# A change to a kernel

A Trainium2 kernel in Tile. Each change is traced through the code before it is run; then its result is given, and at the end why.

## The inputs

From the reference program:

~~~python
kernel_name = 'mk_macaron_d1_jaxref_r8_fc1be9'
def setup_inputs(seed: int=0):
    np.random.seed(seed)
    _w = jnp.asarray
    def _L0_attn_setup():
        import jax, jax.numpy as jnp
        import numpy as np
        import math
        D_MODEL = 128
        N_HEADS = 16
        D_HEAD = D_MODEL // N_HEADS
        BLOCK = 256
        ROPE_BASE = 10000.0
        B, N = (2, 256)
        HEAD_TYPES = np.arange(N_HEADS) % 4
        PI_BITS = (HEAD_TYPES >> 1 & 1).astype(np.float32)
        E_BITS = (HEAD_TYPES & 1).astype(np.float32)
        def _rotate(t, cos, sin):
            t1 = t[..., 0::2]
            t2 = t[..., 1::2]
            r1 = t1 * cos - t2 * sin
            r2 = t1 * sin + t2 * cos
            return jnp.stack([r1, r2], axis=-1).reshape(t.shape)
        key = jax.random.key(seed)
        k1, k2, k3 = jax.random.split(key, 3)
        x = jax.random.normal(k1, (B, N, D_MODEL), dtype=jnp.float32)
        w_qkv = jax.random.normal(k2, (D_MODEL, 3 * D_MODEL), dtype=jnp.float32) * D_MODEL ** (-0.5)
        w_o = jax.random.normal(k3, (D_MODEL, D_MODEL), dtype=jnp.float32) * D_MODEL ** (-0.5)
        log_xi = jnp.full((N_HEADS,), math.log(BLOCK / 8.0), dtype=jnp.float32)
        return {'x': x, 'w_qkv': w_qkv, 'w_o': w_o, 'log_xi': log_xi}
    _L0_attn_in = _L0_attn_setup()
    def _L0_ffn_setup():
        import jax, jax.numpy as jnp
        import numpy as np
        D_MODEL = 128
        D_FF = 512
        NUM_EXPERTS = 8
        TOP_K = 2
        BATCH = 4
        SEQ = 256
        key = jax.random.key(seed)
        ks = jax.random.split(key, 8)
        s = 0.02
        x = jax.random.normal(ks[0], (BATCH, SEQ, D_MODEL), dtype=jnp.float32)
        router_w = jax.random.normal(ks[1], (D_MODEL, NUM_EXPERTS), dtype=jnp.float32) * s
        router_b = jnp.zeros((NUM_EXPERTS,), dtype=jnp.float32)
        W1 = jax.random.normal(ks[2], (NUM_EXPERTS, D_MODEL, D_FF), dtype=jnp.float32) * s
        b1 = jnp.zeros((NUM_EXPERTS, D_FF), dtype=jnp.float32)
        W2 = jax.random.normal(ks[3], (NUM_EXPERTS, D_FF, D_MODEL), dtype=jnp.float32) * s
        b2 = jnp.zeros((NUM_EXPERTS, D_MODEL), dtype=jnp.float32)
        return {'x': x, 'router_w': router_w, 'router_b': router_b, 'W1': W1, 'b1': b1, 'W2': W2, 'b2': b2}
    _L0_ffn_in = _L0_ffn_setup()
    _d = {'L0_attn_x': _L0_attn_in['x'], 'L0_attn_w_qkv': _L0_attn_in['w_qkv'], 'L0_attn_w_o': _L0_attn_in['w_o'], 'L0_attn_log_xi': _L0_attn_in['log_xi'], 'L0_ffn_router_w': _L0_ffn_in['router_w'], 'L0_ffn_router_b': _L0_ffn_in['router_b'], 'L0_ffn_W1': _L0_ffn_in['W1'], 'L0_ffn_b1': _L0_ffn_in['b1'], 'L0_ffn_W2': _L0_ffn_in['W2'], 'L0_ffn_b2': _L0_ffn_in['b2']}
    _x0 = _d['L0_attn_x']
    _d['L0_attn_x'] = jax.random.normal(jax.random.fold_in(jax.random.key(seed), 1), (8, 512, 128), dtype=_x0.dtype)
    del _x0
    return _d
~~~

## The kernel

This version passes the check below. Parts that the changes do not touch are left out, as marked.

~~~python
from collections import deque
from contextlib import ExitStack, contextmanager
from functools import partial
import concourse.bass as bass
import concourse.tile as tile
from concourse import mybir
from concourse.bass import ts
from concourse.masks import make_causal_mask, make_identity, make_lower_triangular
from concourse._compat import with_exitstack
FP = mybir.dt.float32
BF = mybir.dt.bfloat16
I32 = mybir.dt.int32
# ... lines 13 to 15 left out
PSUM = bass.MemoryType.PSUM
SP = mybir.EngineType.SP
P = 128
B, N, D = 8, 512, 128
T = N // P
H, DH = 16, 8
G = H // 4
SLOT = 32
E, FF = 8, 512
C = FF // P
LN_EPS = 1e-5
MASKED = -1e30
COL_POS = 8
COL_MAX = 9
# ... lines 30 to 37 stand in the diff
    w = {}
    rw_sb = const.tile([P, E], FP, name=f"rw_{names}")
    nc.scalar.dma_start(rw_sb, aps["router_w"])
    rb_sb = const.tile([P, E], FP, name=f"rb_{names}")
# ... lines 42 to 59 left out
    xi_sb = const.tile([P, H], FP, name=f"xi_{names}")
    nc.scalar.dma_start(xi_sb, aps["log_xi"].partition_broadcast(P))
    ident = const.tile([P, P], FP, name=f"ident_{names}")
    make_identity(nc, ident)
    sel = const.tile([E, E, P], FP, name=f"sel_{names}")
    nc.gpsimd.memset(sel, 1.0)
    nc.gpsimd.affine_select(
        out=sel, in_=sel, compare_op=ALU.is_equal, fill=0.0, base=0,
        pattern=[[-1, E], [0, P]], channel_multiplier=1,
    )
    before = const.tile([P, E, E], FP, name=f"before_{names}")
# ... lines 71 to 87 left out
class General:
    def __init__(self, tc, ctx, aps, names, nb):
        self.tc, self.nc, self.names, self.nb = tc, tc.nc, names, nb
        nc = self.nc
        def pool(name, bufs, **kw):
            return ctx.enter_context(tc.tile_pool(name=f"{name}_{names}", bufs=bufs, **kw))
        self.const = pool("const", 1)
        self.xp = pool("xp", 3)
        self.xo = pool("xo", 2)
        self.p1 = pool("p1", 1)
        self.p2 = pool("p2", 2)
        self.p3 = pool("p3", 3)
        self.small = pool("small", 2)
        self.ps_big = pool("ps_big", 2, space=PSUM)
        self.ps_y = pool("ps_y", 1, space=PSUM)
        self.ps_o = pool("ps_o", 1, space=PSUM)
        self.ps_t = pool("ps_t", 2, space=PSUM)
        self.__dict__.update(common_constants(nc, self.const, aps, names))
        const = self.const
        b1T = const.tile([P, E * C], FP, name=f"b1T_{names}")
        b1_ps = self.ps_t.tile([P, 512], FP, tag="tr", name=f"b1ps_{names}")
        nc.tensor.transpose(b1_ps[:, : E * C], self.b1_sb, self.ident[: E * C, : E * C])
        nc.vector.tensor_copy(b1T, b1_ps[:, : E * C])
        self.b1T = b1T
        self.causal = const.tile([P, P], FP, name=f"causal_{names}")
        make_causal_mask(nc, self.causal, mask_val=MASKED)
        self.causal_T = const.tile([P, P], FP, name=f"causalT_{names}")
        make_lower_triangular(nc, self.causal_T, val=MASKED, diag=False)
        self.qpads, self.kpads, self.vpads = [], [], []
        for i in range(nb):
            q_ = const.tile([P, T, H, SLOT], FP, name=f"qpad_{i}_{names}")
            k_ = const.tile([P, T, H, SLOT], FP, name=f"kpad_{i}_{names}")
            v_ = const.tile([P, T, H, SLOT], FP, name=f"vpad_{i}_{names}")
            for t_ in (q_, k_, v_):
                nc.gpsimd.memset(t_, 0.0)
            for t in range(T):
                nc.gpsimd.tensor_copy(q_[:, t, :, COL_POS], self.decay)
            nc.vector.tensor_copy(
                k_[:, :, :, COL_POS], self.pos_sb.unsqueeze(2).to_broadcast([P, T, H])
            )
            nc.gpsimd.memset(k_[:, :, :, COL_MAX], 1.0)
            nc.gpsimd.memset(v_[:, :, :, DH], 1.0)
            self.qpads.append(q_)
            self.kpads.append(k_)
            self.vpads.append(v_)
    def layernorm_T(self, xt, key):
        nc, small = self.nc, self.small
        stats = small.tile([P, T, 6], FP, tag="stats", name=f"stats_{key}")
        mv = small.tile([P, T, 2], FP, tag="mv", name=f"mv_{key}")
# ... lines 137 to 142 left out
        rstd = small.tile([P, T], FP, tag="rstd", name=f"rstd_{key}")
        nc.gpsimd.tensor_tensor(rstd, var, self.neg_half, ALU.pow)
        xn = self.p2.tile([P, T, D], FP, tag="xn", name=f"xn_{key}")
# ... lines 146 to 150 left out
        tp = self.ps_t.tile([P, N], FP, tag="tr", name=f"xnT_ps_{key}")
# ... lines 152 to 156 left out
    def router(self, xnT, key):
        nc, small = self.nc, self.small
# ... lines 159 to 191 left out
        gates = small.tile([P, T, E], FP, tag="gates", name=f"gates_{key}")
# ... lines 193 to 280 left out
    def slots_T(self, pad, g, dst_name, tag, copy):
        tp = self.ps_t.tile([P, N], FP, tag="tr", name=f"{dst_name}_ps")
# ... lines 283 to 288 left out
        dst = self.p2.tile([P, N], FP, tag=tag, name=dst_name)
        copy(dst, tp)
        return dst
    def scores_shifted(self, key, g, i, o):
# ... lines 293 to 316 left out
        for kt in range(T):
            n = N - kt * P
            for pr in range(2):
# ... lines 320 to 332 left out
                ee = self.p3.tile([P, 2, N], FP, tag="ee", name=f"ee_{key}_{g}_{kt}_{pr}")
# ... lines 334 to 341 left out
    def attention(self, xt, dst, key, i):
# ... lines 343 to 345 left out
        for g in range(G):
# ... lines 347 to 357 left out
            nc.vector.tensor_tensor(
                o_tok[:, :, ts(g, 32)].rearrange("p t (h d) -> p t h d", d=DH),
                op[:, :, :, :DH], rec.unsqueeze(3).to_broadcast([P, T, 4, DH]), ALU.mult,
            )
        tp = self.ps_t.tile([P, N], FP, tag="tr", name=f"aT_ps_{key}")
        for t in range(T):
            nc.tensor.transpose(tp[:, ts(t, P)], o_tok[:, t, :], self.ident)
        aT = self.p2.tile([P, N], FP, tag="oT", name=f"aT_{key}")
        nc.scalar.copy(aT, tp)
        pp = self.ps_t.tile([P, T, D], FP, tag="tr", name=f"proj_ps_{key}")
        for t in range(T):
            nc.tensor.matmul(
                pp[:, t, :], aT[:, ts(t, P)], self.wo_sb, start=True, stop=True
            )
        nc.vector.tensor_tensor(dst, pp, xt, ALU.add)
def general_path(tc, aps):
    with ExitStack() as ctx:
        s = General(tc, ctx, aps, "gen", 1)
        nc = tc.nc
        with tc.For_i(0, B, 1) as b:
            xt = s.xp.tile([P, T, D], FP, tag="x", name="x_gen")
            nc.sync.dma_start(xt, aps["x"][bass.ds(b, 1)].rearrange("o (t p) d -> p (o t) d", p=P))
            x1 = s.xo.tile([P, T, D], FP, tag="x1", name="x1_gen")
            s.ffn(xt, x1, "gf")
            x2 = s.xo.tile([P, T, D], FP, tag="x2", name="x2_gen")
            s.attention(x1, x2, "ga", 0)
            x3 = s.xo.tile([P, T, D], FP, tag="x3", name="x3_gen")
            s.ffn(x2, x3, "gg")
            nc.sync.dma_start(
# ... lines 387 to 394 stand in the diff
        self.parts = [(t, min(3 if cap > 4 * P else 4, self.ct - t))
                      for t in range(0, self.ct, 3 if cap > 4 * P else 4)]
        self.placed = 0
        self.pieces = E * (len(self.parts) * (1 + C) + self.ct) + 1
class InTurn:
    def __init__(self, main):
        self.main = main
    def __getattr__(self, name):
        op = getattr(self.main.nc.gpsimd, name)
        def call(*args, **kw):
            ins = op(*args, **kw)
            self.main.in_turn(ins.ins)
            if name == "indirect_dma_start":
                self.main.behind_mark(ins.ins)
            return ins
        return call
class Main:
    def __init__(self, tc, ctx, aps):
        self.tc, self.nc, self.aps = tc, tc.nc, aps
        nc = self.nc
        def pool(name, bufs, **kw):
            return ctx.enter_context(tc.tile_pool(name=name, bufs=bufs, **kw))
        self.const = pool("const", 1)
        self.p1 = pool("p1", 1)
        self.p2 = pool("p2", 2)
        self.p3 = pool("p3", 6)
        self.small = pool("small", 2)
        self.fp = pool("fp", 2)
        self.yp = pool("yp", 6)
        self.evac, self.phase, self.turn = "act", 0, (None, [])
        self.pool = InTurn(self)
        self.jobs, self.mark = deque(), None
        self.adds, self.unit = deque(), 0
        const = self.const
        self.x = [const.tile([P, T, D], FP, name=f"x_{b}") for b in range(B)]
        def load(name, shape, src, engine=nc.sync):
            t = const.tile(shape, FP, name=name)
            engine.dma_start(t, src)
            return t
# ... lines 434 to 445 stand in the diff
        self.w2_sb = const.tile([P, E, C, D], FP, name="w2_sb")
        self.b2_sb = const.tile([P, E, D], FP, name="b2_sb")
        self.slots()
        b1_sb = load("b1_sb", [E * C, P], aps["b1"].rearrange("e (c p) -> (e c) p", p=P))
        for e in range(4):
# ... lines 451 to 454 left out
            if e == 2:
                self.clear(1)
        self.rope_sb = load("rope_sb", [P, 2, T, DH], aps["rope"])
        pos_sb = load("pos_sb", [P, T], aps["pos"])
        xi_sb = load("xi_sb", [P, H], aps["log_xi"].partition_broadcast(P))
        self.wqkv_sb = const.tile([P, 3 * D], FP, name="wqkv_sb")
        self.wo_sb = const.tile([P, D], FP, name="wo_sb")
        self.loads = deque(partial(self.load_expert, e, up) for e in range(4, E) for up in (True, False))
        self.loads.insert(3, partial(self.load_x, 5))
        self.loads.insert(6, partial(self.load_x, 6))
        self.loads.extend([
# ... lines 466 to 472 stand in the diff
        nc.gpsimd.memset(before, 1.0)
        nc.gpsimd.affine_select(
            out=before, in_=before, compare_op=ALU.is_gt, fill=0.0, base=0,
            pattern=[[1, E], [-1, E]], channel_multiplier=0,
# ... lines 477 to 481 left out
        nc.gpsimd.affine_select(
            out=self.earlier, in_=self.earlier, compare_op=ALU.is_gt, fill=0.0, base=0,
            pattern=[[1, P]], channel_multiplier=-1,
# ... lines 485 to 487 left out
        nc.gpsimd.affine_select(
            out=self.keep, in_=self.keep, compare_op=ALU.is_ge, fill=0.0, base=0,
            pattern=[[1, P]], channel_multiplier=-1,
        )
        self.ones = const.tile([P, P], BF, name="ones")
        nc.gpsimd.memset(self.ones, 1.0)
        self.ones_f = const.tile([P, 1], FP, name="ones_f")
        nc.gpsimd.memset(self.ones_f, 1.0)
# ... lines 496 to 501 stand in the diff
        self.recs = const.tile([P, B, G, T, 4], FP, name="recs")
        self.ops, self.o_tok, self.normal, self.whole = {}, {}, {}, {}
    @contextmanager
    def banks(self, *pools):
        self.phase += 1
        with ExitStack() as ctx:
            for name, bufs in pools:
                setattr(self, f"ps_{name}", ctx.enter_context(
                    self.tc.tile_pool(name=f"ps_{name}_{self.phase}", bufs=bufs, space=PSUM)
                ))
            yield
    def in_turn(self, ins, scatter=False):
        last, scatters = self.turn
        for before in [last] if scatter else [last, *scatters]:
            if before is not None:
                self.tc.add_manual_dep(
                    ins, before.name,
                    mybir.DependencyInfo(
                        mybir.DependencyClass.NoSync, mybir.DependencyReason.DATA
                    ),
                    reason="order of the program",
                )
        self.turn = (last, [*scatters, ins]) if scatter else (ins, [])
    def behind_mark(self, ins):
        if self.mark is not None:
            self.tc.add_manual_dep(
                ins, self.mark.name,
                mybir.DependencyInfo(mybir.DependencyClass.Sync, mybir.DependencyReason.DATA),
                reason="transfers kept apart",
            )
    def enter(self, transfers, urgent, ahead):
        new = [(urgent, transfer) for transfer in transfers]
        if ahead:
            self.jobs.extendleft(reversed(new))
        else:
            self.jobs.extend(new)
    def transfer(self, second=False):
        if self.jobs and (
            not second or len(self.jobs) > 4 or any(urgent for urgent, _ in self.jobs)
        ):
            self.jobs.popleft()[1]()
    def additions(self):
        while self.adds and self.adds[0][0] <= self.unit:
            self.adds.popleft()[1]()
    def bank(self, shape, name):
        return self.ps_m.tile(shape, FP, tag="m", name=name)
    def bias_columns(self):
        nc = self.nc
        self.b1T = self.const.tile([P, E * C], FP, name="b1T")
        b1_ps = self.bank([P, 512], "b1_ps")
        nc.tensor.transpose(b1_ps[:, : E * C], self.b1_sb, self.ident[: E * C, : E * C])
        nc.vector.tensor_copy(self.b1T, b1_ps[:, : E * C])
    def load_x(self, *seqs):
        for b in seqs:
            self.nc.sync.dma_start(self.x[b], self.aps["x"][b].rearrange("(t p) d -> p t d", p=P))
    def load_expert(self, e, up):
        nc, aps = self.nc, self.aps
        if up:
            nc.sync.dma_start(self.w1_sb[:, e, :], aps["w1"][e])
        else:
# ... lines 562 to 568 stand in the diff
        self.nc.sync.dma_start(
# ... lines 570 to 576 stand in the diff
        self.qpad = const.tile([P, T, H, SLOT], FP, name="qpad")
        self.kpad = const.tile([P, T, H, SLOT], FP, name="kpad")
        self.vpads = [const.tile([P, T, H, SLOT], FP, name=f"vpad_{i}") for i in range(2)]
        for t_ in (self.qpad, self.kpad, *self.vpads):
            self.nc.scalar.copy(
                t_.rearrange("p t h s -> p (t h s)"),
                self.zeros[:, 0, 0:1].to_broadcast([P, T * H * SLOT]),
            )
    def attention_constants(self):
        nc, const = self.nc, self.const
        pos_sb, xi_sb = self.pos_sb, self.xi_sb
        nc.scalar.activation(xi_sb, xi_sb, AF.Exp)
        self.rope2 = const.tile([P, 2, T, 2 * DH], FP, name="rope2")
        for j in range(2):
            nc.vector.tensor_copy(
                self.rope2.rearrange("p a t (d two) -> p a t d two", two=2)[..., j], self.rope_sb
            )
        decay = const.tile([P, H], FP, name="decay")
        nc.vector.reciprocal(decay, xi_sb)
        nc.vector.memset(decay.rearrange("p (a two) -> p a two", two=2)[:, :, 0], 0.0)
        ndp = const.tile([P, T, H], FP, name="ndp")
        for t in range(T):
            nc.vector.tensor_scalar(
                ndp[:, t, :], decay, pos_sb[:, t : t + 1], -1.0, ALU.mult, ALU.mult
# ... lines 601 to 604 left out
        nc.vector.tensor_copy(
            self.kpad[:, :, :, COL_POS], pos_sb.unsqueeze(2).to_broadcast([P, T, H])
# ... lines 607 to 610 left out
    def layernorm(self, xt, key):
        nc, small = self.nc, self.small
        stats = small.tile([P, T, 6], FP, tag="stats", name=f"stats_{key}")
        mv = small.tile([P, T, 2], FP, tag="mv", bufs=3, name=f"mv_{key}")
        for t in range(T):
            nc.vector.bn_stats(stats[:, t, :], xt[:, t, :])
        yield
        for t in range(T):
            nc.vector.bn_aggr(mv[:, t, :], stats[:, t, :])
        var = small.tile([P, T], FP, tag="var", bufs=3, name=f"var_{key}")
        nc.vector.tensor_scalar(var, mv[:, :, 1], LN_EPS, None, ALU.add)
# ... lines 622 to 631 stand in the diff
        return xn
    def normalise(self, b):
        self.normal[b] = yield from self.layernorm(self.x[b], f"n{b}")
    def transposed(self, xn, key, copy):
# ... lines 636 to 649 stand in the diff
        g.seen = const.tile([P, E], BF, name=f"seen_{key}")
        return g
    def route(self, g, i, urgent=False, ahead=False, early=False):
        nc, small, tc = self.nc, self.small, self.tc
        b = g.seqs[i]
        key = f"{g.key}_{b}"
        if b in self.normal:
            xn = self.normal.pop(b)
        else:
            xn = yield from self.layernorm(self.x[b], key)
        xnT = self.transposed(xn, key, nc.vector.tensor_copy)
        yield
        lp = self.bank([P, 512], f"lg_ps_{key}")
        for t in range(T):
            nc.tensor.matmul(
                lp[:, ts(t, E)], xnT[:, ts(t, P)], self.rw_sb, start=True, stop=True
            )
        lg = small.tile([P, T, E], FP, tag="lg", name=f"lg_{key}")
        nc.vector.tensor_tensor(
            lg, lp[:, : T * E].rearrange("p (t e) -> p t e", e=E),
            self.rb_sb.unsqueeze(1).to_broadcast([P, T, E]), ALU.add,
        )
        this = lg.unsqueeze(3).to_broadcast([P, T, E, E])
        other = lg.unsqueeze(2).to_broadcast([P, T, E, E])
        gt = small.tile([P, T, E, E], FP, tag="gt", name=f"gt_{key}")
        eq = small.tile([P, T, E, E], FP, tag="eq", name=f"eq_{key}")
        nc.vector.tensor_tensor(gt, other, this, ALU.is_gt)
        nc.vector.tensor_tensor(eq, other, this, ALU.is_equal)
        yield
# ... lines 679 to 682 left out
        rank = small.tile([P, T, E], FP, tag="rank", name=f"rank_{key}")
        nc.vector.tensor_reduce(rank, gt, AX.X, ALU.add)
        mask = small.tile([P, T, E], BF, tag="mask", name=f"mask_{key}")
        nc.vector.tensor_scalar(mask, rank, 2.0, None, ALU.is_lt)
        yield
        if not early:
            yield
# ... lines 690 to 692 left out
        for t in range(T - 1):
            nc.tensor.matmul(
                pos[:, t + 1 :, :], self.ones,
                mask[:, t : t + 1, :].to_broadcast([P, T - 1 - t, E]),
                start=False, stop=(i == 0 and t == T - 2),
            )
        if i > 0:
            nc.tensor.matmul(
                pos, self.ones, g.seen.unsqueeze(1).to_broadcast([P, T, E]),
                start=False, stop=True,
            )
        posb = small.tile([P, T, E], FP, tag="posb", name=f"posb_{key}")
        nc.vector.scalar_tensor_tensor(
            posb, pos, float(E), self.number.unsqueeze(1).to_broadcast([P, T, E]),
            ALU.mult, ALU.add,
        )
        sm = small.tile([P, T, 2, E], FP, tag="sm", name=f"sm_{key}")
        for r in range(2):
            nc.vector.scalar_tensor_tensor(
                sm[:, :, r, :], rank, float(r), posb, ALU.is_equal, ALU.mult
# ... lines 713 to 723 stand in the diff
            self.in_turn(ins, scatter=True)
            self.behind_mark(ins)
            g.placed += 1
        self.enter([partial(scatter, t, r) for t in range(T) for r in range(2)], urgent, ahead)
        with nc.allow_low_precision(reason="counts of at most 32, exact in bf16"):
            by_e = mask.rearrange("p t e -> p e t")
            if i == 0:
                nc.vector.tensor_reduce(g.seen, by_e, AX.X, ALU.add)
            else:
                more = small.tile([P, E], BF, tag="more", name=f"more_{key}")
                nc.vector.tensor_reduce(more, by_e, AX.X, ALU.add)
                nc.vector.tensor_tensor(g.seen, g.seen, more, ALU.add)
        yield
        top = small.tile([P, T], FP, tag="top", name=f"top_{key}")
        nc.vector.tensor_reduce(top, lg, AX.X, ALU.max)
        ex = small.tile([P, T, E], FP, tag="ex", name=f"ex_{key}")
        nc.vector.tensor_tensor(
            ex, lg, top.unsqueeze(2).to_broadcast([P, T, E]), ALU.subtract
        )
        yield
        nc.scalar.activation(ex, ex, AF.Exp)
        yield
        nc.vector.scalar_tensor_tensor(ex, rank, 1.0, ex, ALU.is_equal, ALU.mult)
        e2 = small.tile([P, T], FP, tag="e2", name=f"e2_{key}")
        nc.vector.tensor_reduce(e2, ex, AX.X, ALU.max)
        tot = small.tile([P, T], FP, tag="tot", name=f"tot_{key}")
        nc.vector.tensor_scalar(tot, e2, 1.0, 2.0, ALU.add, ALU.mult)
        nc.vector.reciprocal(g.gates[:, i, :, 0], tot)
        nc.vector.tensor_tensor(g.gates[:, i, :, 1], g.gates[:, i, :, 0], e2, ALU.mult)
        yield
    def close_group(self, g, k):
        assert g.placed == 2 * T * len(g.seqs)
        nc = self.nc
        cp = self.bank([P, 512], f"cnt_ps_{g.key}")
# ... lines 758 to 773 stand in the diff
            def turn(t0, nt):
                n0, n = t0 * rows, nt * rows
# ... lines 776 to 787 stand in the diff
                nc.tensor.matmul(
                    z[:, :n], self.w1_sb[:, e, ts(c, P)], xT[:, n0 : n0 + n],
                    start=True, stop=True,
                )
                bias = self.b1T[:, e * C + c : e * C + c + 1]
                dst = h[:, c, n0 : n0 + n]
                if self.evac == "act":
                    ins = nc.scalar.activation(dst, z[:, :n], AF.Relu, bias=bias)
                else:
                    ins = nc.vector.tensor_scalar(dst, z[:, :n], bias, 0.0, ALU.add, ALU.max)
                self.mark = ins.ins
            return (
                h, [partial(turn, *p) for p in g.parts],
                [partial(wide, *p, c) for p in g.parts for c in range(C)],
            )
        def down(e, h):
            ys = self.fp.tile([P, CT, D], FP, tag="ysb", name=f"ysb_{key}_{e}")
            def out(t):
                y = self.bank([P, D], f"y_{key}_{e}_{t}")
                for c in range(C):
                    nc.tensor.matmul(
                        y[:rows], h[:, c, ts(t, rows)], self.w2_sb[:, e, c, :],
                        start=(c == 0), stop=(c == C - 1),
                    )
                ins = nc.vector.tensor_tensor(
# ... lines 813 to 819 stand in the diff
                    )
            return [partial(out, t) for t in range(g.ct)]
        loaded = [fetch(0), fetch(1)]
        yield
        h, turns, wides = up(0, loaded.pop(0))
        for piece in turns:
            piece()
            yield
        loaded.append(fetch(2))
        downs = []
        for e in range(E):
# ... lines 831 to 835 left out
            last = turns[-1] if turns else None
            for i, piece in enumerate(wides):
                piece()
                yield
                k = -(-len(rest) // (len(wides) - i)) if rest else 0
                for other in rest[:k]:
                    other()
                    if other is last and e + 3 < E:
                        loaded.append(fetch(e + 3))
                    yield
# ... lines 846 to 849 left out
        for piece in downs:
            piece()
            yield
    def combine(self, g, i, dst=None, urgent=False, ahead=False):
        nc = self.nc
        b = g.seqs[i]
        x = self.x[b]
        self.whole[b] = False
        def add(t, yts):
            for r in range(2):
                nc.vector.scalar_tensor_tensor(
                    x[:, t, :], yts[r], g.gates[:, i, t, r : r + 1], x[:, t, :],
                    ALU.mult, ALU.add,
                )
            if t == T - 1:
                self.whole[b] = True
                if dst is not None:
                    nc.sync.dma_start(dst[b].rearrange("(t p) d -> p t d", p=P), x)
        yts = {}
        def gather(t, r):
            yt = self.yp.tile([P, D], FP, tag=f"yt{r}", name=f"yt_{g.key}_{b}_{t}_{r}")
            self.pool.indirect_dma_start(
                out=yt[:, :], out_offset=None, in_=g.ys[: E * g.cap, :],
                in_offset=bass.IndirectOffsetOnAxis(
                    ap=g.back[:, i, t, r : r + 1], axis=0
                ),
            )
            yts[t, r] = yt
            if r == 1:
# ... lines 879 to 884 stand in the diff
        key = f"a{b}"
        assert self.whole[b], b
        xn = yield from self.layernorm(self.x[b], key)
        xnT = self.transposed(xn, key, nc.vector.tensor_copy)
        yield
        qkv = self.p1.tile([P, T, 2 * D], FP, tag="qkv", name=f"qkv_{key}")
        for t in range(T):
            pp = self.bank([P, 512], f"qkv_ps_{key}_{t}")
            nc.tensor.matmul(
                pp[:, : 3 * D], xnT[:, ts(t, P)], self.wqkv_sb, start=True, stop=True
# ... lines 895 to 899 left out
            if t % 2:
                yield
# ... lines 902 to 905 left out
        for j in range(2):
            r.append(self.p1.tile(shape, FP, tag=f"r{j}", name=f"r{j}_{key}"))
            nc.vector.tensor_tensor(
                r[j], turned, self.rope2[:, j].unsqueeze(2).to_broadcast(shape), ALU.mult
# ... lines 910 to 913 left out
        nc.vector.tensor_tensor(turned[..., 1::2], r[1][..., 0::2], r[0][..., 1::2], ALU.add)
# ... lines 915 to 921 left out
    def operands(self, b, g):
        for pad, name, copy in (
            (self.qpad, "qT", self.nc.vector.tensor_copy), (self.kpad, "kT", self.nc.scalar.copy)
        ):
            tp = self.bank([P, N], f"{name}_ps_{b}_{g}")
# ... lines 927 to 932 left out
            dst = self.p2.tile([P, N], FP, tag=name, name=f"{name}_{b}_{g}")
# ... lines 934 to 936 left out
    STEPS = [[(0, 0)], [(1, 0)], [(2, 0), (3, 256)]]
    def scores(self, b, g, s):
        nc = self.nc
        qT, kT = self.ops[b, g, "qT"], self.ops[b, g, "kT"]
        parts = self.STEPS[s]
        width = max(c0 + N - kt * P for kt, c0 in parts)
# ... lines 943 to 950 left out
        ee = self.p2.tile([P, 4, N], FP, tag="ee", name=f"ee_{b}_{g}_{s}")
        for pr in range(2):
            two = slice(2 * pr, 2 * pr + 2)
            nc.scalar.activation(ee[:, two, :width], st[:, two, :width], AF.Exp)
        return ee
    def causal(self, s, ee, pr):
        parts = self.STEPS[s]
        d = ee.rearrange("p h (a c) -> p h a c", c=256)[:, 2 * pr : 2 * pr + 2, : len(parts), :P]
        ins = self.nc.vector.tensor_tensor(
# ... lines 960 to 962 left out
        self.mark = ins.ins
# ... lines 964 to 994 left out
    def finish(self, b):
        nc = self.nc
        tp = self.bank([P, N], f"aT_ps_{b}")
# ... lines 998 to 1054 left out
):
# ... lines 1056 to 1060 left out
    flags = ctx.enter_context(tc.tile_pool(name="flags", bufs=1))
    bad = flags.tile([1, 1], I32, name="bad")
    def run(*streams):
        for s in streams:
            for _ in s:
                pass
    def weave(*streams):
        steps = sorted(
            (a + (b - a) * (j + 0.5) / n, k)
            for k, (_, n, a, b) in enumerate(streams) for j in range(n)
        )
        for _, k in steps:
            next(streams[k][0], None)
        run(*(st[0] for st in streams))
    def take(stream, n):
        for _ in range(n):
            if next(stream, STOP) is STOP:
                return
            yield
    def chain(*streams):
        for s in streams:
            yield from s
    with ExitStack() as main:
        m = Main(tc, main, aps)
        main.enter_context(tc.manual_schedule(engines={
            mybir.EngineType.PE, mybir.EngineType.Activation, mybir.EngineType.DVE,
            mybir.EngineType.SP,
        }))
        f0 = m.open_group([0, 1], 351, 0, "f0")
# ... lines 1090 to 1097 stand in the diff
            for i, b in enumerate(g.seqs):
                place[g.key[0] == "f"][b] = (g, i)
        def close(g):
            m.close_group(g, order.index(g))
# ... lines 1102 to 1105 left out
        def step(*streams):
            for st in streams:
                next(st, None)
        def transfers(n):
            for _ in range(n):
                m.transfer()
# ... lines 1112 to 1114 left out
        first, core, tail, ends = -30, len(units), 118, 135
        due = {}
        def at(u, stream, steps, each=1):
            for k in range(0, steps, each):
                due.setdefault(u + k // each, []).append((stream, min(each, steps - k)))
        def routed(u, g, i, urgent=False, ahead=False):
            r = m.route(g, i, urgent, ahead, u < 0)
            if g is not f1:
                at(u, r, 3)
                u += 3
            at(u, r, 7 if u < 0 else 8)
        def combined(u, g, i, dst=None, urgent=False, ahead=False):
            at(u, m.combine(g, i, dst, urgent, ahead), 1)
# ... lines 1128 to 1132 left out
        def surround(n, att):
# ... lines 1134 to 1144 left out
            fill = now[0] if now else iter(())
            if now:
                now[1] -= quota
            if att:
                ee = m.scores(*units[n])
            last, m.oT = m.oT, None
# ... lines 1151 to 1154 left out
            m.held = (*units[n], ee) if att else None
            m.evac = "dve" if att and n % seq not in (8, 9, 10) else "act"
            run(take(fill, 1 if quota else 0))
            m.evac = "act"
            if att:
                m.causal(units[n][2], ee, 0)
            m.transfer()
            if last is not None:
                m.outputs(*last)
            if att:
                m.causal(units[n][2], ee, 1)
            if not att:
                m.additions()
            work = due.pop(n, [])
            todo = max(quota - 1, 0)
            for k, (stream, steps) in enumerate(work):
                some = todo // (len(work) - k + 1)
                run(take(stream, steps))
                run(take(fill, some))
                todo -= some
            run(take(fill, todo))
            m.additions()
            m.transfer(second=True)
        m.held = m.oT = None
        with m.banks(("m", 8)):
            n = [m.normalise(b) for b in range(5)]
            r = [m.route(f0, 0, early=True), m.route(f0, 1, early=True), m.route(f1, 0, True, early=True)]
            step(n[0], n[0], n[1], n[1], n[0], n[0])
            step(r[0], n[1], n[1], r[0], r[1], r[0], r[0])
            transfers(8)
            step(r[1], r[1], r[1], n[2], n[2])
            transfers(8)
            step(n[3], n[3], n[4], n[4], *[r[0], r[1]] * 3, n[2], n[2])
            step(r[2], r[2], r[2], n[3], n[4], n[3], n[4])
            run(*r[:2], *n)
            m.bias_columns()
            at(first, r[2], 4)
            routed(first + 1, f1, 1, urgent=True)
            routed(first + 3, f1, 2, urgent=True)
            routed(-22, f2, 0, urgent=True)
            combined(-16, f0, 0, urgent=True, ahead=True)
            routed(-14, f2, 1, urgent=True)
            combined(-12, f0, 1, urgent=True)
            routed(-10, f2, 2, urgent=True)
            at(-10, m.project(0), 8)
            for b in range(B):
                u = b * seq
                if b == 2:
                    combined(7, f1, 0, urgent=True, ahead=True)
                elif b > 2:
                    combined(u - (17 if b == 5 else 21), *place[True][b], urgent=b == 5, ahead=b == 5)
                if b > 0:
                    at(u - 10, m.project(b), 8)
                for g in range(G):
                    at(u + g * per - 2, m.operands(b, g), 2)
                at(u + seq + 2, m.finish(b), 2)
                routed(u + seq + 4, *place[False][b], urgent=b in (1, 5, 6, 7), ahead=b == 7)
# ... lines 1212 to 1218 stand in the diff
                if u == first:
                    m.attention_constants()
                for _ in range(min(2, len(m.loads))):
                    m.loads.popleft()()
# ... lines 1223 to 1242 stand in the diff
    )
    with tc.If(flag > 0):
        general_path(tc, aps)
_INS = [
# ... lines 1247 to 1249 left out
def _shape_constants():
# ... lines 1251 to 1255 left out
    table = np.concatenate([table, table], axis=-1).reshape(2, T, P, DH)
    rope = np.ascontiguousarray(table.transpose(2, 0, 1, 3)).astype(np.float32)
    return rope, np.ascontiguousarray(p.reshape(T, P).T)
def kernel(**inputs):
# ... lines 1260 to 1269 left out
    for name, a in given:
        arrays[f"in_{name}_dram"] = a
        args.append(
            nc.dram_tensor(
# ... lines 1274 to 1276 left out
    args.append(nc.dram_tensor("out_0_dram", (B, N, D), FP, kind="ExternalOutput").ap())
# ... lines 1278 to 1281 left out
~~~

## The check

Each version is built for the chip and then run in the instruction-level simulator with its race detector on. The run must end, and the outputs must be finite and agree with the reference within bounds. A version can fail by a data race, a semaphore race, a deadlock, NaN or inf, wrong values, a read of memory that it has not written, or a refusal by the build. The simulator fills memory that was never written with NaN and refuses most reads of bytes that still belong to an earlier tile. Tile gives a tile its slot at its first write; tiles of one tag take their slots in the order in which the code first writes them, while other ready work may be reordered; a deadlock over slots is found when the kernel is built.

## Change 1, to the kernel above

~~~diff
--- before.py
+++ after.py
@@ -30,8 +30,9 @@
 SUM_LIMIT = 2.0**60
 W_LIMIT = 1e15
 LARGEST = 3.4e38
-ROOMS = [(2, 351), (3, 480), (4, 640)]
-CAP = max(cap for _, cap in ROOMS)
+ROOMS = [(2, 351, False), (3, 480, False), (3, 480, False), (4, 640, True), (2, 351, True)]
+CAP = max(cap for _, cap, _ in ROOMS)
+NOWHERE = 1e6
 CT = -(-CAP // P)
 STOP = object()
 def common_constants(nc, const, aps, names):
@@ -387,8 +388,9 @@
                 aps["out"][bass.ds(b, 1)].rearrange("o (t p) d -> p (o t) d", p=P), x3
             )
 class Group:
-    def __init__(self, seqs, cap, key, xs, ys):
+    def __init__(self, seqs, cap, key, xs, ys, tagged):
         self.seqs, self.cap, self.key, self.xs, self.ys = seqs, cap, key, xs, ys
+        self.tagged, self.width = tagged, D + 2 * tagged
         self.ct = -(-cap // P)
         self.rows = cap // self.ct
         assert self.ct * self.rows == cap
@@ -434,12 +436,15 @@
         self.load_x(0, 1)
         self.rw_sb = load("rw_sb", [P, E], aps["router_w"], nc.scalar)
         self.rb_sb = load("rb_sb", [P, E], aps["router_b"].partition_broadcast(P), nc.scalar)
-        zeros = self.zeros = const.tile([P, CT, D], FP, name="zeros")
-        nc.vector.memset(zeros, 0.0)
+        zeros = self.zeros = const.tile([P, CT, D + 2], FP, name="zeros")
+        nc.vector.memset(zeros[:, :, :D], 0.0)
+        nc.vector.memset(zeros[:, :, D:], NOWHERE)
         self.xs, self.ys = [], []
-        for i, (n, cap) in enumerate(ROOMS):
-            self.xs.append(self.tc.dram_tile([E * n * N, D], FP, name=f"xs_{i}"))
-            self.ys.append(self.tc.dram_tile([E * cap, D], FP, name=f"ys_{i}"))
+        for i, (n, cap, tagged) in enumerate(ROOMS):
+            self.xs.append(self.tc.dram_tile([E * n * N, D + 2 * tagged], FP, name=f"xs_{i}"))
+            self.ys.append(self.tc.dram_tile(
+                [2 * n * N * tagged + E * cap, D], FP, name=f"ys_{i}"
+            ))
         self.clear(0)
         self.load_x(2)
         self.w1_sb = const.tile([P, E, FF], FP, name="w1_sb")
@@ -466,7 +471,8 @@
             partial(nc.sync.dma_start, self.wqkv_sb, aps["w_qkv"]), partial(self.load_x, 7),
             partial(nc.sync.dma_start, self.wo_sb, aps["w_o"]),
         ])
-        self.loads.extend(partial(self.clear, 2, t) for t in range(CT))
+        self.loads.extend(partial(self.clear, 2, t) for t in range(4))
+        self.later = deque(partial(self.clear, i, t) for i, n in ((3, 5), (4, 3)) for t in range(n))
         self.ident = ident = const.tile([P, P], FP, name="ident")
         make_identity(nc, ident)
         self.before = before = const.tile([P, E, E], FP, name="before")
@@ -496,6 +502,16 @@
         self.number = const.tile([P, E], FP, name="number")
         nc.gpsimd.iota(self.number, [[1, E]], base=0, channel_multiplier=0,
                        allow_small_or_imprecise_dtypes=True)
+        self.place = const.tile([P, T], FP, name="place")
+        nc.gpsimd.iota(self.place, [[2 * P, T]], base=0, channel_multiplier=2,
+                       allow_small_or_imprecise_dtypes=True)
+        self.row = {}
+        for _, cap, tagged in ROOMS:
+            if tagged:
+                ct = -(-cap // P)
+                self.row[cap] = const.tile([P, ct], FP, name=f"row_{cap}")
+                nc.gpsimd.iota(self.row[cap], [[cap // ct * E, ct]], base=0, channel_multiplier=E,
+                               allow_small_or_imprecise_dtypes=True)
         self.b1_sb = b1_sb
         self.pos_sb, self.xi_sb = pos_sb, xi_sb
         self.counts = const.tile([1, 6, E], FP, name="counts")
@@ -562,7 +578,8 @@
             nc.sync.dma_start(self.w2_sb[:, e], aps["w2"][e].rearrange("(c p) d -> p c d", p=P))
             nc.sync.dma_start(self.b2_sb[:, e], aps["b2"][e].partition_broadcast(P))
     def clear(self, i, part=None):
-        cap = ROOMS[i][1]
+        _, cap, tagged = ROOMS[i]
+        width = D + 2 * tagged
         ct = -(-cap // P)
         rows = cap // ct
         first, n = (0, ct) if part is None else (part, 1)
@@ -570,7 +587,7 @@
             self.xs[i][E * rows * first : E * rows * (first + n), :].rearrange(
                 "(p e r) d -> p e r d", p=rows, e=E
             ),
-            self.zeros[:rows, :n].unsqueeze(1).to_broadcast([rows, E, n, D]),
+            self.zeros[:rows, :n, :width].unsqueeze(1).to_broadcast([rows, E, n, width]),
         )
     def slots(self):
         const = self.const
@@ -622,10 +639,10 @@
         rstd = small.tile([P, T], FP, tag="rstd", bufs=3, name=f"rstd_{key}")
         self.pool.tensor_tensor(rstd, var, self.neg_half, ALU.pow)
         yield
-        xn = self.p3.tile([P, T, D], FP, tag="xn", name=f"xn_{key}")
+        xn = self.p3.tile([P, T, D + 2], FP, tag="xn", name=f"xn_{key}")
         for t in range(T):
             nc.vector.tensor_scalar(
-                xn[:, t, :], xt[:, t, :], mv[:, t, 0:1], rstd[:, t : t + 1],
+                xn[:, t, :D], xt[:, t, :], mv[:, t, 0:1], rstd[:, t : t + 1],
                 ALU.subtract, ALU.mult,
             )
         yield
@@ -636,14 +653,15 @@
         nc = self.nc
         tp = self.bank([P, N], f"xnT_ps_{key}")
         for t in range(T):
-            nc.tensor.transpose(tp[:, ts(t, P)], xn[:, t, :], self.ident)
+            nc.tensor.transpose(tp[:, ts(t, P)], xn[:, t, :D], self.ident)
         xnT = self.p2.tile([P, N], FP, tag="xnT", name=f"xnT_{key}")
         copy(xnT, tp)
         return xnT
     def open_group(self, seqs, cap, i, key):
         const = self.const
-        g = Group(seqs, cap, key, self.xs[i], self.ys[i])
+        g = Group(seqs, cap, key, self.xs[i], self.ys[i], ROOMS[i][2])
         assert len(seqs) <= ROOMS[i][0] and cap <= ROOMS[i][1]
+        assert not g.tagged or cap == ROOMS[i][1]
         g.to = const.tile([P, len(g.seqs), T, 2], I32, name=f"to_{key}")
         g.back = const.tile([P, len(g.seqs), T, 2], I32, name=f"back_{key}")
         g.gates = const.tile([P, len(g.seqs), T, 2], FP, name=f"gates_{key}")
@@ -713,11 +731,16 @@
             )
         nc.vector.tensor_reduce(g.to[:, i], sm, AX.X, ALU.max)
         nc.vector.tensor_scalar(g.back[:, i], g.to[:, i], E * g.cap - 1, None, ALU.min)
+        if g.tagged:
+            nc.vector.tensor_copy(xn[:, :, D], g.to[:, i, :, 0])
+            nc.vector.tensor_scalar(
+                xn[:, :, D + 1], self.place, float(2 * N * i), None, ALU.add
+            )
         def scatter(t, r):
             ins = nc.gpsimd.indirect_dma_start(
                 out=g.xs[:, :],
                 out_offset=bass.IndirectOffsetOnAxis(ap=g.to[:, i, t, r : r + 1], axis=0),
-                in_=xn[:, t, :], in_offset=None,
+                in_=xn[:, t, : g.width], in_offset=None,
             ).ins
             tc.declare_no_dep(ins, group=f"xs_{g.key}", reason="no row has two tokens")
             tc.add_to_no_dep_group(f"xs_{g.key}", ins)
@@ -758,16 +781,42 @@
         nc.tensor.matmul(cp[:1, :E], self.ones[:, 0:1], g.seen, start=True, stop=True)
         nc.vector.tensor_scalar(self.counts[:, k], cp[:1, :E], -float(g.cap), None, ALU.add)
     def experts(self, g):
-        nc = self.nc
+        nc, tc = self.nc, self.tc
         key = g.key
         rows = g.rows
+        home = {}
         def fetch(e):
-            xb = self.fp.tile([P, CT, D], FP, tag="xb", bufs=4, name=f"xb_{key}_{e}")
+            xb = self.fp.tile([P, CT, D + 2], FP, tag="xb", bufs=4, name=f"xb_{key}_{e}")
             nc.sync.dma_start(
-                xb[:rows, : g.ct],
+                xb[:rows, : g.ct, : g.width],
                 g.xs[: E * g.cap, :].rearrange("(t p e) d -> e p t d", p=rows, e=E)[e],
             )
             return xb
+        def homes(e, xb):
+            row = self.row[g.cap][:rows]
+            second = self.small.tile([P, CT], FP, tag="second", name=f"second_{key}_{e}")
+            nc.vector.scalar_tensor_tensor(
+                second[:rows, : g.ct], xb[:rows, : g.ct, D], -float(e), row,
+                ALU.add, ALU.not_equal,
+            )
+            nc.vector.tensor_tensor(
+                second[:rows, : g.ct], second[:rows, : g.ct], xb[:rows, : g.ct, D + 1], ALU.add
+            )
+            home[e] = self.small.tile([P, CT], I32, tag="home", bufs=3, name=f"home_{key}_{e}")
+            nc.vector.scalar_tensor_tensor(
+                home[e][:rows, : g.ct], row, float(2 * N * len(g.seqs) + e),
+                second[:rows, : g.ct], ALU.add, ALU.min,
+            )
+        def send(e, t, ys):
+            ins = nc.gpsimd.indirect_dma_start(
+                out=g.ys[:, :],
+                out_offset=bass.IndirectOffsetOnAxis(ap=home[e][:rows, t : t + 1], axis=0),
+                in_=ys[:rows, t, :], in_offset=None,
+            ).ins
+            tc.declare_no_dep(ins, group=f"ys_{key}", reason="no two rows have the same home")
+            tc.add_to_no_dep_group(f"ys_{key}", ins)
+            self.in_turn(ins, scatter=True)
+            self.behind_mark(ins)
         def up(e, xb):
             xT = self.fp.tile([P, CAP], FP, tag="xT", name=f"xT_{key}_{e}")
             h = self.fp.tile([P, C, CAP], FP, tag="h", name=f"h_{key}_{e}")
@@ -776,12 +825,14 @@
                 tp = self.bank([P, N], f"xbT_ps_{key}_{e}_{t0}")
                 for t in range(nt):
                     nc.tensor.transpose(
-                        tp[:, ts(t, rows)], xb[:rows, t0 + t, :], self.ident[:rows, :rows]
+                        tp[:, ts(t, rows)], xb[:rows, t0 + t, :D], self.ident[:rows, :rows]
                     )
                 if self.evac == "act":
                     nc.scalar.copy(xT[:, n0 : n0 + n], tp[:, :n])
                 else:
                     nc.vector.tensor_copy(xT[:, n0 : n0 + n], tp[:, :n])
+                if g.tagged and t0 == 0:
+                    homes(e, xb)
             def wide(t0, nt, c):
                 n0, n = t0 * rows, nt * rows
                 z = self.bank([P, N], f"z_{key}_{e}_{n0}_{c}")
@@ -813,7 +864,9 @@
                     ys[:rows, t, :], y[:rows], self.b2_sb[:rows, e], ALU.add
                 )
                 self.mark = ins.ins
-                if t == g.ct - 1:
+                if g.tagged:
+                    self.enter([partial(send, e, t, ys)], True, False)
+                elif t == g.ct - 1:
                     nc.sync.dma_start(
                         g.ys[: E * g.cap, :].rearrange("(t p e) d -> e p t d", p=rows, e=E)[e],
                         ys[:rows, : g.ct],
@@ -879,6 +932,29 @@
                 self.adds.append((self.unit + 2, partial(add, t, [yts[t, 0], yts[t, 1]])))
         self.enter([partial(gather, t, r) for t in range(T) for r in range(2)], urgent, ahead)
         yield
+    def collect(self, g, i, dst, parts=1):
+        nc = self.nc
+        b = g.seqs[i]
+        x = self.x[b]
+        yr = self.p2.tile([P, T, 2, D], FP, tag="ee", name=f"yr_{b}")
+        src = g.ys[2 * N * i : 2 * N * (i + 1), :].rearrange("(t p r) d -> p t r d", p=P, r=2)
+        n = T // parts
+        for k in range(parts):
+            nc.sync.dma_start(yr[:, ts(k, n)], src[:, ts(k, n)])
+        yield
+        for t in range(T):
+            for r in range(2):
+                nc.vector.scalar_tensor_tensor(
+                    x[:, t, :], yr[:, t, r], g.gates[:, i, t, r : r + 1], x[:, t, :],
+                    ALU.mult, ALU.add,
+                )
+            if t % n == n - 1:
+                k = t // n
+                nc.sync.dma_start(
+                    dst[b].rearrange("(t p) d -> p t d", p=P)[:, ts(k, n)], x[:, ts(k, n)]
+                )
+            if parts == 1:
+                yield
     def project(self, b):
         nc = self.nc
         vpad = self.vpads[b % 2]
@@ -1090,8 +1166,8 @@
         f1 = m.open_group([2, 3, 4], 480, 1, "f1")
         f2 = m.open_group([5, 6, 7], 480, 2, "f2")
         g0 = m.open_group([0, 1], 351, 1, "g0")
-        g1 = m.open_group([2, 3, 4, 5], 640, 2, "g1")
-        g2 = m.open_group([6, 7], 351, 0, "g2")
+        g1 = m.open_group([2, 3, 4, 5], 640, 3, "g1")
+        g2 = m.open_group([6, 7], 351, 4, "g2")
         order = [f0, f1, f2, g0, g1, g2]
         place = {True: {}, False: {}}
         for g in order:
@@ -1212,7 +1288,7 @@
             for i in range(2):
                 combined(89, g0, i, out, urgent=True)
             for i in range(4):
-                combined(tail, g1, i, out, urgent=True)
+                at(tail + 2 + 3 * i, m.collect(g1, i, out), 5)
             at(tail, m.verdict(bad), 2)
             for u in range(first, 0):
                 surround(u, False)
@@ -1223,20 +1299,19 @@
         with m.banks(("st", 1), ("o", 1), ("m", 3)):
             for u in range(core + 2):
                 surround(u, u < core)
+                if u >= 12 and m.later:
+                    m.later.popleft()()
         with m.banks(("m", 8)):
             for u in range(core + 2, ends):
                 surround(u, False)
             run(fills["g2"][0])
             assert not due, due
-            for i in range(2):
-                run(m.combine(g2, i, out))
-            m.mark = None
             while m.jobs:
                 m.transfer()
-                m.unit += 1
-                m.additions()
-            m.unit += 2
-            m.additions()
+            assert not m.adds
+            last = [m.collect(g2, i, out, parts=2) for i in range(2)]
+            step(*last)
+            run(*last)
     flag = nc.values_load(
         bad[0:1, 0:1], min_val=0, max_val=1,
         skip_runtime_bounds_check_because="a comparison gives 0 or 1",
~~~

### Trace

1. Diff in order.
 - `ROOMS` gets five entries with a `tagged` flag. `Group` gets `width` 128 or 130.
 - `zeros` grows to `[P, CT, D + 2]`, with its last two columns at 1e6. Tagged `xs` is 130 wide, and tagged `ys` gains `2 * n * N` rows.
 - `loads` keeps `clear(2, t)`. `later` clears rooms 3 and 4.
 - `place` and `row[cap]` are iota constants.
 - `clear` slices `:width`. `xn` is 130 wide, and transposes read `:D`.
 - `g1` and `g2` move to rooms 3 and 4. `route` writes two tag columns, and the scatter sends `:g.width`.
 - `experts` gains `homes` (tags `second`, bufs 2; `home`, bufs 3) and `send`. The scatters of results go through `jobs`.
 - `collect` replaces `combine` for g1 and g2, with `yr` in p2 tag `ee`. The tail's drain changes.

2. Is every tag column written before it is read? Untagged scatters read `xn[:, t, :128]` only. Tagged ones follow `tensor_copy(xn[:, :, D], g.to[:, i, :, 0])` and the `D + 1` write, both traced before `self.enter`. `xb` is read at columns D and D+1 only if `g.tagged`, and `fetch` loads `: g.width`. Empty slots hold 1e6 from `clear`. `slots()` still reads `self.zeros[:, 0, 0:1]`, which is 0. Every read has its writer.

3. Is the home arithmetic right? A row is `E*pos + e`, and `fetch` gives partition p, tile t the row `E*(t*rows + p) + e`. `row` is `E*rows*t + E*p`, so `(tag - e) != row` is 0 for the first choice and 1 for the second. `place` is `2*(128t + p)`, shifted by `2N*i`. The sum is `2*token + choice`, below `2*N*len`. Empty slots take `row + 2N*len + e`, whose largest value for g1 is 4096 + 5119 = 9215, in a tensor of 2*4*512 + 5120 = 9216 rows. Homes are unique and in bounds, and fp32 holds them exactly. `collect` reads `(t p r)`, the same order.

4. Are the clears complete? Room 3 needs 640/128 = 5 parts and room 4 needs 3: `((3, 5), (4, 3))`. They are popped one per unit from unit 12, so done by 19. g1's first route starts at 2*12+16 = 40. `clear(0)` and `clear(1)` now read 128 of each 130 columns, so their source has dims p, e, r and d that no longer merge. The Trainium skill does not state a limit on dims for this copy; it stays a risk.

5. Are the operands legal? The new vector operations are SBUF to SBUF at partition 0. `home` is int32 and is written from exact integers. The `yr` tile is `[P, 4, 2, 128]` fp32, 4096 bytes; `ee` is `[P, 4, 512]` fp32, 8192 bytes, so the slot does not grow.

6. When are the `send` jobs issued? `self.enter([partial(send, e, t, ys)], True, False)` appends to the back of `jobs`. The printed part of `surround` pops twice a unit: `m.transfer()` and `m.transfer(second=True)`. A consistency check: `combined(-16, f0, 0, ...)` enters 8 gathers, the additions come 2 units later, and `project(0)` starts at -10 with `assert self.whole[b]`. Two pops a unit fit that closely.

7. What else is in the queue? Three steps a group, four groups and 8 sequences make `len(units)` 96, so `seq` is 12. At 89 two `combined(89, g0, ...)` enter 16 gathers. `routed` for b=6 starts at 88 and enters 8 scatters about 95; b=7 starts at 100 and enters 8 more, ahead, about 107. g1's last route (b=5) starts at 76 and enters its scatters about 83, so g1's experts cannot begin much before 88. They used to be due by `tail` = 118. `pieces` for g1 is 8*(2*5 + 5) + 1 = 121, about 4 a unit.

8. Do expert 0's sends leave before their slots are wanted? `home` has 3 slots. `homes(3, xb)` is called from `turn` with `t0 == 0` of expert 3, which appears to run in the third expert iteration (part of that loop is left out). Pieces before it: 2 + 10 + 15 = 27, so it is written between about units 95 and 99. `ysb` comes from `self.fp`, bufs 2, so expert 2's first `out` (piece 42 onward, about unit 99) wants expert 0's slot. The sends of expert 0 are entered about 92 to 95, behind 16 gathers. The last is at best pop 21; one pop falls in unit 89 and two in each later unit, so it goes in unit 99. If the b=6 scatters get in between, it goes about 103. So `home[3]` is written in the code before `send(0, 4, ...)` exists.

9. Does that close harmlessly? The Vector engine's order is fixed by `manual_schedule`. `home[3]`'s write must wait until all readers of `home[0]` are done, `send(0, 4)` among them. That send calls `self.behind_mark(ins)`, a Sync dependency on the latest `self.mark`. By then the mark comes from a later `out` or `wide`; the first is a Vector instruction behind the `home[3]` write. Write waits for send, and send waits for a later Vector instruction: a cycle over a slot. No printed line makes the expert stream hold back until its sends are popped.

10. Does the total catch up later? From 89 until the collect, the jobs up to g1's last send are 16 + 8 + 8 + 40 = 72. `at(tail + 2 + 3 * i, m.collect(g1, i, out), 5)` traces the first read at unit 120. Pops before it are 1 + 2*30 + 1 = 62. About ten sends would still be untraced when `collect` reads `g.ys`, so it would read rows with no writer yet. The queue is short even if the slots were ample.

11. The end: `while m.jobs: m.transfer()` issues the remaining sends before g2's collects. `assert not m.adds` holds, since the last combines to add are g0's, around 89 to 100. That place closes.

12. Weighing: the tagging arithmetic holds. The fault is the rate of the queue. The slot cycle on `home` (and `ysb`) is met first, when the kernel is built; a read of unwritten `ys` rows would come after it. The exact quotas and some lines of `surround` are left out, so the timing rests on the window from about 88 to 118. The forecast is a deadlock over slots.

Verdict before the run: it deadlocks (chance of passing: 30 in 100).

### Result

The version deadlocked.

~~~text
DeadlockException: Deadlock detected!
Tile home_g1_3_6461 (needed by I-6462, InstTensorScalarPtr from kernel.py::806) is waiting for a slot of tag 'home' of pool 'small' (bufs=3); all of that tag's slots are held by home_g1_0_6087, home_g1_1_6125, home_g1_2_6274.
If the tiles on a line above must be live at the same time, raise bufs= for their tag or give some of them another tag.
  line 1353, in kernel: with _tile.TileContext(nc) as tc:
~~~

## Trying a fix

Steps 8 and 9 found this: `home_g1_3` is the tile refused, and `home_g1_0`, `home_g1_1`, `home_g1_2` hold all 3 slots. Issuing each `send` inside `out` keeps its slot's readers ahead of reuse and also removes step 10's backlog; more slots would cure only the former.

~~~diff
--- before.py
+++ after.py
@@ -866,5 +866,5 @@
                 self.mark = ins.ins
                 if g.tagged:
-                    self.enter([partial(send, e, t, ys)], True, False)
+                    send(e, t, ys)
                 elif t == g.ct - 1:
                     nc.sync.dma_start(
~~~

Expert 0's sends now stand in the code before `home` of expert 3 and `ysb` of expert 2, and each depends only on earlier instructions, its own addition being the mark. Collects from unit 120 likely find every send traced. The risks are the left-out schedule of the fills, a semaphore race among sends issued closer together, and faults in `collect` that the deadlock hid. A pass is somewhat more likely than not. Chance of passing: 66 in 100.

The patched version was refused by the build.

~~~text
ValueError: Unable to balance aps with more than 3 dims for APs xs_0_99 and zeros_94 with shapes [2808, 1, 1, 128] and [117, 8, 3, 128]; aps [[128, 2808], [1, 1], [1, 1], [1, 128]] and [[650, 117], [0, 8], [130, 3], [1, 128]]
  Generated at kernel.py:586
  line 1353, in kernel: with _tile.TileContext(nc) as tc:
~~~

### A second try, on top of the first

The run shows the deadlock gone; the build now stops at a fault that it hid. `clear(0)` writes `xs_0`, whose 2808 rows are 117 * 8 * 3. Its source is `zeros[:rows, :n, :width]`, printed as steps 650, 0, 130 and 1. The change widened `zeros` to `D + 2`, so the counts 3 and 128 no longer merge into 384, and four dims remain where the build balances three; `clear(1)` has the same with 4. Step 4 had named this risk. A repair can use packed zeros for untagged rooms, and needs one row of 130 for tagged ones. One flat tile holds both: its last `D + 2` columns are zeros and the two markers. The copies into `yr` in `collect` are also written with four dims, so they are folded to three.

~~~diff
--- before.py
+++ after.py
@@ -437,7 +437,8 @@
         self.rw_sb = load("rw_sb", [P, E], aps["router_w"], nc.scalar)
         self.rb_sb = load("rb_sb", [P, E], aps["router_b"].partition_broadcast(P), nc.scalar)
-        zeros = self.zeros = const.tile([P, CT, D + 2], FP, name="zeros")
-        nc.vector.memset(zeros[:, :, :D], 0.0)
-        nc.vector.memset(zeros[:, :, D:], NOWHERE)
+        self.blank = const.tile([P, CT * D + 2], FP, name="zeros")
+        nc.vector.memset(self.blank[:, : CT * D], 0.0)
+        nc.vector.memset(self.blank[:, CT * D :], NOWHERE)
+        zeros = self.zeros = self.blank[:, : CT * D].rearrange("p (t d) -> p t d", d=D)
         self.xs, self.ys = [], []
         for i, (n, cap, tagged) in enumerate(ROOMS):
@@ -584,9 +585,14 @@
         rows = cap // ct
         first, n = (0, ct) if part is None else (part, 1)
+        if tagged:
+            assert n == 1
+            source = self.blank[:rows, (CT - 1) * D :].unsqueeze(1)
+        else:
+            source = self.zeros[:rows, :n]
         self.nc.sync.dma_start(
             self.xs[i][E * rows * first : E * rows * (first + n), :].rearrange(
                 "(p e r) d -> p e r d", p=rows, e=E
             ),
-            self.zeros[:rows, :n, :width].unsqueeze(1).to_broadcast([rows, E, n, width]),
+            source.unsqueeze(1).to_broadcast([rows, E, n, width]),
         )
     def slots(self):
@@ -938,8 +944,10 @@
         x = self.x[b]
         yr = self.p2.tile([P, T, 2, D], FP, tag="ee", name=f"yr_{b}")
-        src = g.ys[2 * N * i : 2 * N * (i + 1), :].rearrange("(t p r) d -> p t r d", p=P, r=2)
+        src = g.ys[2 * N * i : 2 * N * (i + 1), :].rearrange("(t p r) d -> p t (r d)", p=P, r=2)
         n = T // parts
         for k in range(parts):
-            nc.sync.dma_start(yr[:, ts(k, n)], src[:, ts(k, n)])
+            nc.sync.dma_start(
+                yr[:, ts(k, n)].rearrange("p t r d -> p t (r d)"), src[:, ts(k, n)]
+            )
         yield
         for t in range(T):
~~~

The source of `clear(0)` again has steps 640, 0 and 1, as before the change, and tagged clears have one row per slot with both markers. The tile shrinks from 650 to 642 columns. `fetch` has three dims on both sides. What remains is the simulator's verdict on semaphores and races among the direct sends, plus the left-out fill schedule before the collects. A pass is more likely than not. Chance of passing: 66 in 100.

The patched version passed the check.

The runs confirm that issuing each `send` inside `out` removes the deadlock, and that packed zeros let `clear` build; the patched version was not run on a chip. Both patches cure their faults. Given up are the queue's pacing of sends and their dependency on a later `mark`. More pops per unit in `surround`, with more slots for `home` and perhaps for `ysb`, is another place. The folding in `collect` was not tested alone and is not proven necessary.

Three statements of the second try need correction. The 2808 rows are the slice that `clear(0)` writes; `xs_0` itself has 8 * 2 * 512 = 8192 rows. In the repaired `clear(0)` the source steps are 642, 0 and 1, not 640, 0 and 1, because `zeros` is now a view of a tile of 642 columns; what matters is that the counts 3 and 128 merge again. The separate row of 130 was not needed to make the tagged clears fit: each takes one part, so its slice of the wider tile already kept only three dims. It is there because the packed tile has its markers only at the end.

## Why change 1 failed

A slot is freed only after its tile's readers, and `manual_schedule` fixes the Vector order, so no reader may wait on an instruction behind the slot's next write. The message shows the held slots; that a send waits for a Vector instruction behind the write of `home[3]` follows from `behind_mark` and the order of the queue, whose exact units rest on left-out lines. Before the change, `out` issued its one store directly and no home tile existed.

The second rule is the build's: a copy may keep at most three dims after merging. Equal pitch and width had let the last two dims of `zeros` merge.

On a chip. The build stops while the instructions are being ordered, so no program exists and nothing reaches a chip.

The trace in hindsight. The forecast of a deadlock was right, and steps 8 and 9 decided it. Step 8 is loose in one count: "2 + 10 + 15 = 27" covers the pieces before the third iteration, whose first wide likely also runs before the write. The conclusion stands. The unit numbers rest on left-out quotas.

Step 4's doubt about the dims of `clear(0)` proved real: once the deadlock was gone, the build refused that copy. The deadlock was reported first, so the first run could not show it. Step 12 foresaw only unwritten `ys` rows as the fault behind the slot cycle.

Step 10 was never run as traced, because the patched version issues sends from `out` and so leaves no backlog of them. Step 8's worry over `ysb` is not named by the message, and that pool kept its size in the patched version.

To carry over. When a change moves a tile's last readers into a shared job queue, count the jobs already ahead of them and compare the pop rate with the rate at which the producer stream takes new slots of that tag. When it widens a tile, recount the dims of every copy that takes a narrower slice.
